# The tail of the kernel: the last two down-projections, the last four token tiles' final LayerNorm, residual add and store

A Trainium2 kernel in raw Bass, reviewed for correctness before it was run.

## The reference

~~~python
import numpy as np
import jax
import jax.numpy as jnp
def _softmax(x, axis=-1):
    return jax.nn.softmax(x, axis=axis)
def _gelu(x):
    return jax.nn.gelu(x, approximate=True)
def _silu(x):
    return jax.nn.silu(x)
def _sigmoid(x):
    return jax.nn.sigmoid(x)
def _layernorm(x, axis=-1, eps=1e-05):
    m = jnp.mean(x, axis=axis, keepdims=True)
    v = jnp.var(x, axis=axis, keepdims=True)
    return (x - m) / jnp.sqrt(v + eps)
def _scatter_add(tgt, idx, src, axis=0):
    return tgt.at[idx].add(src)
def _segment_sum(src, seg, n):
    return jax.ops.segment_sum(src, seg, n)
kernel_name = 'mk_sandwich_d1_jaxref_r8_b0f2b5'
def setup_inputs(seed: int=0):
    np.random.seed(seed)
    _w = jnp.asarray
    def _L0_attn_setup():
        import jax, jax.numpy as jnp
        import numpy as np
        D_MODEL = 256
        N_HEADS = 32
        N_KV_HEADS = 8
        HEAD_DIM = D_MODEL // N_HEADS
        N_GROUPS = N_HEADS // N_KV_HEADS
        THETA = 10000.0
        def _rope_tables(T, dim):
            inv_freq = 1.0 / THETA ** (jnp.arange(0, dim, 2, dtype=jnp.float32) / dim)
            t = jnp.arange(T, dtype=jnp.float32)
            freqs = jnp.outer(t, inv_freq)
            return (jnp.cos(freqs), jnp.sin(freqs))
        def _apply_rope(x, cos, sin):
            half = x.shape[-1] // 2
            x1, x2 = (x[..., :half], x[..., half:])
            c = cos[None, None, :, :]
            s = sin[None, None, :, :]
            return jnp.concatenate([x1 * c - x2 * s, x2 * c + x1 * s], axis=-1)
        key = jax.random.key(seed)
        ks = jax.random.split(key, 6)
        b, T = (2, 256)
        d = D_MODEL
        dkv = N_KV_HEADS * HEAD_DIM
        sc = 1.0 / np.sqrt(d)
        x = jax.random.normal(ks[0], (b, T, d), dtype=jnp.float32)
        Wq = jax.random.normal(ks[1], (d, d), dtype=jnp.float32) * sc
        Wk = jax.random.normal(ks[2], (d, dkv), dtype=jnp.float32) * sc
        Wv = jax.random.normal(ks[3], (d, dkv), dtype=jnp.float32) * sc
        Wo = jax.random.normal(ks[4], (d, d), dtype=jnp.float32) * sc
        b_out = jax.random.normal(ks[5], (d,), dtype=jnp.float32) * 0.01
        return {'x': x, 'Wq': Wq, 'Wk': Wk, 'Wv': Wv, 'Wo': Wo, 'b_out': b_out}
    _L0_attn_in = _L0_attn_setup()
    def _L0_ffn_setup():
        import jax, jax.numpy as jnp
        import numpy as np
        E, TOPK, H, I, NSH = (8, 2, 256, 640, 2)
        B, S = (2, 128)
        key = jax.random.key(seed)
        ks = jax.random.split(key, 8)
        sc = 0.02
        return {'x': jax.random.normal(ks[0], (B, S, H), dtype=jnp.float32), 'w_router': jax.random.normal(ks[1], (E, H), dtype=jnp.float32), 'wg': jax.random.normal(ks[2], (E, I, H), dtype=jnp.float32) * sc, 'wu': jax.random.normal(ks[3], (E, I, H), dtype=jnp.float32) * sc, 'wd': jax.random.normal(ks[4], (E, H, I), dtype=jnp.float32) * sc, 'sg': jax.random.normal(ks[5], (NSH, I, H), dtype=jnp.float32) * sc, 'su': jax.random.normal(ks[6], (NSH, I, H), dtype=jnp.float32) * sc, 'sd': jax.random.normal(ks[7], (NSH, H, I), dtype=jnp.float32) * sc}
    _L0_ffn_in = _L0_ffn_setup()
    _d = {'L0_attn_x': _L0_attn_in['x'], 'L0_attn_Wq': _L0_attn_in['Wq'], 'L0_attn_Wk': _L0_attn_in['Wk'], 'L0_attn_Wv': _L0_attn_in['Wv'], 'L0_attn_Wo': _L0_attn_in['Wo'], 'L0_attn_b_out': _L0_attn_in['b_out'], 'L0_ffn_w_router': _L0_ffn_in['w_router'], 'L0_ffn_wg': _L0_ffn_in['wg'], 'L0_ffn_wu': _L0_ffn_in['wu'], 'L0_ffn_wd': _L0_ffn_in['wd'], 'L0_ffn_sg': _L0_ffn_in['sg'], 'L0_ffn_su': _L0_ffn_in['su'], 'L0_ffn_sd': _L0_ffn_in['sd']}
    _x0 = _d['L0_attn_x']
    _d['L0_attn_x'] = jax.random.normal(jax.random.fold_in(jax.random.key(seed), 1), (8, 256, 256), dtype=_x0.dtype)
    del _x0
    return _d
def reference(L0_attn_x, L0_attn_Wq, L0_attn_Wk, L0_attn_Wv, L0_attn_Wo, L0_attn_b_out, L0_ffn_w_router, L0_ffn_wg, L0_ffn_wu, L0_ffn_wd, L0_ffn_sg, L0_ffn_su, L0_ffn_sd):
    def _L0_attn_ref(x, Wq, Wk, Wv, Wo, b_out):
        import jax, jax.numpy as jnp
        import numpy as np
        D_MODEL = 256
        N_HEADS = 32
        N_KV_HEADS = 8
        HEAD_DIM = D_MODEL // N_HEADS
        N_GROUPS = N_HEADS // N_KV_HEADS
        THETA = 10000.0
        def _rope_tables(T, dim):
            inv_freq = 1.0 / THETA ** (jnp.arange(0, dim, 2, dtype=jnp.float32) / dim)
            t = jnp.arange(T, dtype=jnp.float32)
            freqs = jnp.outer(t, inv_freq)
            return (jnp.cos(freqs), jnp.sin(freqs))
        def _apply_rope(x, cos, sin):
            half = x.shape[-1] // 2
            x1, x2 = (x[..., :half], x[..., half:])
            c = cos[None, None, :, :]
            s = sin[None, None, :, :]
            return jnp.concatenate([x1 * c - x2 * s, x2 * c + x1 * s], axis=-1)
        b, T, d = x.shape
        hd = HEAD_DIM
        q = (x @ Wq).reshape(b, T, N_HEADS, hd).transpose(0, 2, 1, 3)
        k = (x @ Wk).reshape(b, T, N_KV_HEADS, hd).transpose(0, 2, 1, 3)
        v = (x @ Wv).reshape(b, T, N_KV_HEADS, hd).transpose(0, 2, 1, 3)
        cos, sin = _rope_tables(T, hd)
        q = _apply_rope(q, cos, sin)
        k = _apply_rope(k, cos, sin)
        qg = q.reshape(b, N_KV_HEADS, N_GROUPS, T, hd)
        scores = jnp.einsum('bkgtd,bksd->bkgts', qg, k) / jnp.sqrt(jnp.asarray(hd, x.dtype))
        causal = jnp.tril(jnp.ones((T, T), dtype=bool))
        scores = jnp.where(causal[None, None, None, :, :], scores, jnp.asarray(-jnp.inf, x.dtype))
        attn = jax.nn.softmax(scores, axis=-1)
        ctx = jnp.einsum('bkgts,bksd->bkgtd', attn, v)
        ctx = ctx.reshape(b, N_HEADS, T, hd).transpose(0, 2, 1, 3).reshape(b, T, d)
        return ctx @ Wo + b_out
    def _L0_ffn_ref(x, w_router, wg, wu, wd, sg, su, sd):
        import jax, jax.numpy as jnp
        import numpy as np
        E, TOPK, H, I, NSH = (8, 2, 256, 640, 2)
        B, S = (2, 128)
        b, s, h = x.shape
        xt = x.reshape(-1, h)
        T = xt.shape[0]
        logits = jnp.einsum('th,eh->te', xt.astype(jnp.float32), w_router.astype(jnp.float32))
        scores = jax.nn.sigmoid(logits)
        topk_w, topk_i = jax.lax.top_k(scores, TOPK)
        topk_w = topk_w / jnp.sum(topk_w, axis=-1, keepdims=True)
        comb = jnp.zeros((T, E), dtype=xt.dtype)
        comb = comb.at[jnp.arange(T)[:, None], topk_i].add(topk_w.astype(xt.dtype))
        gate = jax.nn.silu(jnp.einsum('th,eih->tei', xt, wg))
        up = jnp.einsum('th,eih->tei', xt, wu)
        expert_out = jnp.einsum('tei,ehi->teh', gate * up, wd)
        out = jnp.einsum('te,teh->th', comb, expert_out)
        sgate = jax.nn.silu(jnp.einsum('th,jih->tji', xt, sg))
        sup = jnp.einsum('th,jih->tji', xt, su)
        out = out + jnp.einsum('tji,jhi->th', sgate * sup, sd)
        return out.reshape(b, s, h)
    x = L0_attn_x
    x = x + _layernorm(_L0_attn_ref(_layernorm(x, axis=-1), L0_attn_Wq, L0_attn_Wk, L0_attn_Wv, L0_attn_Wo, L0_attn_b_out), axis=-1)
    x = x + _layernorm(_L0_ffn_ref(_layernorm(x, axis=-1), L0_ffn_w_router, L0_ffn_wg, L0_ffn_wu, L0_ffn_wd, L0_ffn_sg, L0_ffn_su, L0_ffn_sd), axis=-1)
    return x
_drawn_inputs = setup_inputs
def setup_inputs(seed=0):
    import zlib
    import numpy as np
    out = dict(_drawn_inputs(seed))
    spreads = {}
    factors = {}
    for name, (base, spread) in spreads.items():
        noise = np.random.default_rng([zlib.crc32(name.encode()), seed]).standard_normal(out[name].shape)
        drawn = base * np.exp(spread * noise) if base else spread * noise
        out[name] = jnp.asarray(drawn.astype(out[name].dtype))
    for name, factor in factors.items():
        out[name] = (out[name] * factor).astype(out[name].dtype)
    return out
~~~

## The kernel before

This version passed the check below.

Parts that the change does not touch are left out, as marked.

~~~python
from contextlib import ExitStack
import concourse.bass as bass
from concourse import mybir
F32 = mybir.dt.float32
F32R = mybir.dt.float32r
BF16 = mybir.dt.bfloat16
U32 = mybir.dt.uint32
ALU = mybir.AluOpType
ACT = mybir.ActivationFunctionType
AXX = mybir.AxisListType.X
P = 128
NB = 8
NT = 16
NG = 8
NE = 8
IC = 5
TG = 4
SUB = (2 * NT * P + NE * (P - 1)) // P
WIDE = (SUB - NE + 1) // 2
SLIM = SUB - 2 * WIDE
UNITS = [u for _, u in sorted([((2 * k + 1) / (2 * WIDE), (2 * k, 2)) for k in range(WIDE)] +
                              [((2 * j + 1) / (2 * SLIM), (2 * WIDE + j, 1)) for j in range(SLIM)])]
NK = len(UNITS)
DENSE = TG * IC
CHUNKS = [(0, c % IC, 1) for c in range(DENSE)]
for k in range(NK):
    CHUNKS += [(k + 1, m, 1) for m in range(IC)] if UNITS[k][1] == 2 else [(k + 1, 0, 2), (k + 1, 2, 2), (k + 1, 4, 1)]
LAST = len(CHUNKS)
CHUNKS += [(NK + 1, c % IC, 1) for c in range(DENSE)]
NC = len(CHUNKS)
AHEAD = 20000
PIECES = ((0, 2), (2, 4), (4, 5))
EPS = 1e-5
LEAD = 7
START = -24
LAGS = (8, 12)
LAG = 16
EARLY = 55
SOON = 16
SHARED = 8
WARM = {"mean": (12,), "f_qkv": (0, 0, 0, 34), "early": (14, 5, 4, 3, 3, 3, 3), "late": (6,)}
JOIN = 64
LAST4 = NT - 4
SCALE = 8 ** -0.5
NEVER = -1e30
FRONT = {"f_stats": -96, "f_dev": -93, "f_qkv": -78, "f_taken": -78, "f_rope": -74, "f_first": -69, "f_second": -67, "f_third":
# ... lines 47 to 51 left out
BACK = {"b_turn": 46, "b_turned": 45, "b_out": 53, "b_taken": 54, "b_dev": 55, "b_add": 57, "b_stats2": 61, "b_dev2": 63,
        "b_norm2": 66, "b_turn2": 70, "b_high": 69, "b_low": 68, "b_route": 75, "b_kept": 73}
ORDER = "x a 2 b d l s1 s0 m0 s2 w m1 v t V m2 m3 s3 T W"
PICKS = ((0, 14), (14, 2))
TAILS = (3, 2, 1, 2, 2, 3, 1, 1, 3, 3, 1, 2, 1, 3)
RANK, TOKEN, ROWS0 = 11, 17, 19.0
PICK = {3: [(0, 0)], 4: [(0, 1)], 5: [(0, 2), (0, 3), (0, 4)], 6: [(0, 5), (0, 6)], 7: [(0, 7), (0, 8)], 8: [(0, 9), (1, 0), (1,
        1)], 9: [(1, 2), (1, 3), (1, 4), (1, 5), (1, 6), (1, 7), (1, 8), (1, 9)]}
CHOOSE = {9: [0], 10: [1, 2, 3, 4, 5, 6, 7, 8], 12: [9, 10, 11, 12], 13: [13, 14], 14: [15], 15: [16, 17, 18, 19],
          17: [20, 21], 18: [22]}
def sequence(c):
    return CHUNKS[c][0]
def first_of(q):
    return [c[0] for c in CHUNKS].index(q)
def narrow(c):
    return DENSE <= c < LAST and UNITS[sequence(c) - 1][1] == 1
def wide_of(c):
    return 128 * CHUNKS[c][2] if narrow(c) else 256 if DENSE <= c < LAST else 512
def ends(c):
    return CHUNKS[c][1] + CHUNKS[c][2] == IC
def user(q, m):
# ... lines 73 to 95 left out
def plan():
# ... lines 97 to 165 left out
    for c in range(NC + 4):
# ... lines 167 to 188 left out
        if rows and narrow(c):
            out.append(("xt", sequence(c)))
        out.extend(("split", q, m) for q, m in pieces.get(c, ()))
        if c < NC and not narrow(c):
            out.append(("hh", c))
        if c + 0.5 == ROWS0:
            out.append(("xt", 0))
        if rows and not narrow(c):
            out.append(("xt", sequence(c)))
        if 2 <= c < NC + 2:
            out.append(("down", c - 2))
            if LAST <= c - 2 < NC - 1 and ends(c - 2):
                tg = (c - 2 - LAST) // IC
                stats.extend(range(4 * tg, 4 * tg + 4))
        out.extend(("pick", p, k) for p, k in PICK.get(c, ()))
        out.extend(("choose", k) for k in CHOOSE.get(c, ()))
        if LAST + 4 <= c < LAST + 2 + NT:
            m = c - LAST - 2
            out.extend(("mix", i) for i in ((2 * m - 4, 2 * m - 3) if m < 4 else (m,)))
        if c < NC + 1:
            out.extend(("finish", i) for i in done)
            done = stats[:2]
            stats = stats[2:]
            out.extend(("o_stats", i) for i in done)
        elif c == NC + 1:
            for t in range(4):
                out.append(("last", LAST4 + t))
            out.extend(("finish", LAST4 + t) for t in range(4))
    return out
def banks(stages):
    use, after, lates, pair, count, ring, crossed = {}, {}, {}, {}, [0] * 8, [3, 4, 5, 6], 0
    for s in stages:
        if s[0] == "ring":
            ring = list(s[1])
        elif s[0] in ("mean", "f_qkv", "early", "late", "turn", "back", "b_turn", "b_out", "b_turn2", "b_route"):
            n = 2 if s[0] == "late" else 1
            b = min((b for b in ring if b + n - 1 in ring), key=lambda b: max(ring.index(b + m) for m in range(n)))
# ... lines 226 to 242 left out
            b = s[1] % 4
            count[b] += 1
            use[s] = (b, count[b])
        elif s[0] in ("rank", "token", "xt", "cross"):
            b = 6 + crossed % 2
            crossed += 1
            count[b] += 1
            use[s] = (b, count[b])
        elif s[0] == "down" and CHUNKS[s[1]][1] == 0:
            for b in (4 + sequence(s[1]) % 2,) if DENSE <= s[1] < LAST else (4, 5):
                count[b] += 1
                use["down", s[1], b] = (b, count[b])
    return use, after, lates
class Waits:
    def __init__(self, eng):
        self.eng, self.known = eng, {}
    def wait_ge(self, sem, value):
        if value > self.known.get(sem, 0):
            self.eng.wait_ge(sem, value)
            self.known[sem] = value
def build(nc, x, xt, wqkv, wo, bout, wr, wsh, wa, wb, wc, rope, cf32, cbf, crf, out):
    ctx = ExitStack()
    with ctx:
        def sem(name):
            return ctx.enter_context(nc.semaphore(name))
        def sb(name, shape, dt, stack=ctx):
            return stack.enter_context(nc.sbuf_tensor(name, shape, dt))
        PS = ctx.enter_context(nc.psum_tensor("PS", [P, 4096], F32))
# ... lines 271 to 274 left out
        XT = sb("XT", [P, 2, NT * P], F32, first)
        first.close()
        XH = sb("XH", [P, 2, NT * P], F32R)
        XL = sb("XL", [P, 2, NT * P], F32R)
        RAW0 = sb("RAW0", [P, 3840], F32)
        BN = sb("BN", [P, 51, 6], F32)
        MV = sb("MV", [P, 51, 2], F32)
        VE = sb("VE", [P, 48], F32)
        RS = sb("RS", [P, 48], F32)
        mhalf = sb("mhalf", [P, 1], F32)
        CF = sb("CF", [P, 512], F32)
        identf = CF[:, 0:128]
        LT = CF[:, 128:192]
# ... lines 288 to 293 left out
        CR = sb("CR", [P, 256], BF16)
        ES = sb("ES", [P, NT, NE], F32)
        CMB = sb("CMB", [P, NT, NE], F32)
        WRF = sb("WRF", [P, 16], F32)
        WRX = sb("WRX", [P, 2, 2, 8], F32R)
        behind = ExitStack()
        CTX = sb("CTX", [P, 2, 2, 256], F32, behind)
        CTT = sb("CTT", [P, 2, 256], F32, behind)
        YY = sb("YY", [P, 2, 256], F32, behind)
        BO = sb("BO", [P, 256], F32, behind)
        WO = sb("WO", [P, 2, 256], F32, behind)
        BB = sb("BB", [1, 3, 256], BF16, behind)
        BR = sb("BR", [1, 2, 256], F32, behind)
        B3 = sb("B3", [P, 256], BF16, behind)
        ones3 = sb("ones3", [P, 128], BF16, behind)
        EW = sb("EW", [P, NT, 2 * NE], F32, behind)
# ... lines 310 to 315 left out
        QC = ab("QC", [P, 2, 32, 64], BF16)
        KC = ab("KC", [P, 2, NG, 2, 64], BF16)
        WQ = ab("WQ", [P, 2, 384], F32)
        ROPE = ab("ROPE", [P, 2, 16], F32)
        mean = ab("mean", [P, P], F32)
        RQ = ab("RQ", [P, 2, 384], F32)
        RA = ab("RA", [P, 2, 320], F32)
        RB = ab("RB", [P, 2, 320], F32)
        RR = ab("RR", [P, 2, 320], F32)
        RT = ab("RT", [P, 2, 320], F32)
        QT = ab("QT", [P, 3, 16, 256], BF16)
        KT = ab("KT", [P, 3, NG, 256], BF16)
        VZ = ab("VZ", [P, 4, 2, 4, 96], F32)
        YC = ab("YC", [P, 2, 256], F32)
        RC = ab("RC", [P, 2, 8], F32)
        NMT = ab("NMT", [48, 2, 256], BF16)
        NM = ab("NM", [P, 2, 2, 16], F32)
        NR = ab("NR", [P, 2, 16], F32)
        NBF = ab("NBF", [P, 2, 48], BF16)
        PF = ab("PF", [P, 3, 1536], F32)
        CB = ab("CB", [P, 166], BF16)
# ... lines 337 to 339 left out
        WH = [sb("WH0", [P, 3840], F32R)]
        WL = [sb("WL0", [P, 3840], F32R)]
        SS = sb("SS", [P, 2, 512], F32)
        HF = sb("HF", [P, 2, 512], F32)
        HH = sb("HH", [P, 4, 512], F32R)
        HL = sb("HL", [P, 4, 512], F32R)
        ACC = sb("ACC", [P, NT, 256], F32)
        early = ExitStack()
        RK = sb("RK", [P, 3, 1024], F32, early)
        E46 = sb("E46", [P, 2 * NT, SUB], BF16, early)
        OHV = sb("OHV", [P, 2 * NT, 2, SUB], BF16, early)
        ALO = sb("ALO", [P, 2 * NT, P], BF16, early)
        early.close()
        late = ExitStack()
        YG = sb("YG", [P, NT - 1, 2, 256], F32, late)
        late.close()
        RAW = [RAW0, RAW1]
        WH.append(sb("WH1", [P, 3840], F32R))
        WL.append(sb("WL1", [P, 3840], F32R))
        SG = sb("SG", [P, 3, 128], F32)
        SM = sb("SM", [P, 2, 16], F32)
        SELB = sb("SELB", [P, NT, NE], BF16)
        CNT = sb("CNT", [P, 8], F32)
        C64 = sb("C64", [P, 2, 8, 8], F32)
        NBK = sb("NBK", [P, 2, 8], F32)
        BASE = sb("BASE", [P, 2, 8], F32)
        CUM = sb("CUM", [P, 2, 8], F32)
        FST = sb("FST", [P, 2], F32)
        BACK1 = sb("BACK1", [P, 3, 8], F32)
        SL = sb("SL", [P, NT, NE], F32)
        EQ = sb("EQ", [P, NT, NE], F32)
        SAB = sb("SAB", [P, 2, NT], F32)
        SUMS = sb("SUMS", [P, NT], F32)
        WAB = sb("WAB", [P, 2, NT], F32)
        SIDX = sb("SIDX", [P, 2 * NT], U32)
        LOU = sb("LOU", [P, 2, 2 * NT], U32)
        LOF = sb("LOF", [P, 2, 2 * NT], F32)
        IDS = sb("IDS", [P, 2 * SUB], F32)
        XIDX = sb("XIDX", [P, SUB], U32)
        GE = sb("GE", [P, 2, NK, NE], F32)
        EB = sb("EB", [P, 2, NK], F32)
        WIDX = sb("WIDX", [P, NK], U32)
        XG = sb("XG", [P, 2, 2, 256], F32)
        XGH = sb("XGH", [P, 2, 512], F32R)
        XGL = sb("XGL", [P, 2, 512], F32R)
        YO = sb("YO", [P, 2, 2, 256], F32)
        XN2 = nc.dram_tensor("xn2", (NT * P, 256), F32, kind="Internal").ap()
        YS = nc.dram_tensor("ys", (SUB * P, 256), F32, kind="Internal").ap()
# ... lines 388 to 391 left out
        d_nm = [sem(f"d_nm{a}") for a in range(2)]
        d_cf, d_wq, d_rp, d_cb, d_wo, d_bo, d_wr, d_cr, d_out = (
            sem(n) for n in ("d_cf", "d_wq", "d_rp", "d_cb", "d_wo", "d_bo", "d_wr", "d_cr", "d_out"))
        d_raw = [[sem(f"d_raw{r}{k}") for k in range(3)] for r in range(2)]
        d_sh = [sem(f"d_sh{k}") for k in range(3)]
        d_xn, d_xg, d_ys = ([sem(f"{n}{k}") for k in range(2)] for n in ("d_xn", "d_xg", "d_ys"))
        d_yg = [sem(f"d_yg{i}") for i in range(NT)]
        picked = [sem(f"picked{k}") for k in range(2)]
        dn4, l_acc, o_z = sem("dn4"), sem("l_acc"), sem("o_z")
        zero, bare = sem("zero"), sem("bare")
        wo_s, wo_c, d_b3 = sem("wo_s"), sem("wo_c"), sem("d_b3")
        f_st, f_mv, f_ve, f_rs = (sem(n) for n in ("f_st", "f_mv", "f_ve", "f_rs"))
        d_xt = [sem(f"d_xt{b}") for b in range(NB)]
        centred = sem("centred")
        b_y, b_ve, b_rs, b_x1 = (sem(n) for n in ("b_y", "b_ve", "b_rs", "b_x1"))
        c_st, c_mv, c_ve, c_rs, c_x2, c_xh, c_nb = (sem(n) for n in ("c_st", "c_mv", "c_ve", "c_rs", "c_x2", "c_xh", "c_nb"))
        o_st, o_mv, o_ve, o_rs, o_n, o_y = (sem(n) for n in ("o_st", "o_mv", "o_ve", "o_rs", "o_n", "o_y"))
        r_a, r_r = sem("r_a"), sem("r_r")
        q_1, q_2, q_3, q_4 = (sem(f"q_{k}") for k in range(1, 5))
# ... lines 411 to 419 left out
        def parts_of(i):
            T = i % 2
            r = RQ[:, T, :]
            return (T, r, VZ[:, (i // 2) % 4, T, :, :].rearrange("p a (m x) -> p a m x", x=48), r[:, 320:384].rearrange("p (a m d) -> p a m d", m=2, d=8),
# ... lines 424 to 426 left out
                    KC[:, T, :, :, :].rearrange("p h u (s d) -> p h u s d", d=8))
        def dense(c):
            return not DENSE <= c < LAST
        def both(c, src):
# ... lines 431 to 443 left out
        def lowered(e, c):
            if c >= 0 and narrow(c):
                read(e, ("cross", c))
            elif c >= 0:
                e.wait_ge(h_lo, sum(not narrow(k) for k in range(c + 1)))
        def turned_in(e, i):
            e.wait_ge(d_q[i % 2], 16 * (i // 2 + 1))
# ... lines 451 to 461 left out
        def _(eng):
# ... lines 463 to 547 left out
            def up(c):
                q, ic, n = CHUNKS[c]
                hi, lo = WH[q % 2], WL[q % 2]
                if c < 2:
                    e.wait_ge(expd, 64)
                e.wait_ge(w_lo, IC * q + ic + n)
                if dense(c):
                    tg = (c if c < DENSE else c - LAST) // IC
# ... lines 556 to 591 left out
                                t = mm(o, l[:, at:at + 128], r, k6 == 0 and m == 0, k6 == 5)
                                k6 += 1
                t.then_inc(full[b], 1)
            def cross(c):
                mixed(e, c)
                b = take(("cross", c))
                for i in range(CHUNKS[c][2]):
                    t = eng.transpose(bank(b, 128 * i, 128 * i + 128), HF[:, c % 2, 128 * i:128 * i + 128], identf)
                t.then_inc(full[b], 1)
            def down(c):
                q, ic, n = CHUNKS[c]
                hi, lo = WH[q % 2], WL[q % 2]
                e.wait_ge(h_hi, c + 1)
                lowered(e, c)
                parts = n if narrow(c) else 4 if dense(c) else 2
                for k in range(parts):
                    b = 4 + k // 2 if dense(c) else 4 + q % 2
                    lies = 0 if narrow(c) else k % 2
                    at = 768 * (ic + k) + 512 if narrow(c) else 768 * ic + 512
                    begins = ic == 0 and (k == 0 if narrow(c) else lies == 0)
                    if begins:
                        take(("down", c, b))
                    o = bank(b, 256 * lies, 256 * lies + 256)
                    for m, (l, r) in enumerate(((HH, hi), (HH, lo), (HL, hi))):
                        t = mm(o, l[:, c % 4, 128 * k:128 * k + 128], r[:, at:at + 256], begins and m == 0, ends(c) and m == 2)
                    if c == NC - 1 and k % 2:
                        t.then_inc(dn4, 1)
                if c < NC - 1:
                    t.then_inc(dn, 1)
            def ranks():
                e.wait_ge(picked[0], 10)
                e.wait_ge(picked[1], 10)
                e.wait_ge(d_cr, 16)
                c = take(("rank", 0))
                mm(bank(c, 0, 128), CR[:, 0:128], SELB[:, :, :], True)
                for t in range(NT - 1):
                    mm(bank(c, 8 * t + 8, 128).rearrange("p (t e) -> p t e", e=8), CR[:, 128:256],
# ... lines 629 to 651 left out
            for s in stages:
# ... lines 653 to 714 left out
                            t = mm(bank(c, 0, 16), a[:, k, 128 * i:128 * i + 128], WRX[:, k, :, :].rearrange("p a e -> p (a e)"),
                                   k == 0 and a is XH, k == 1 and a is XL)
                    t.then_inc(full[c], 1)
                elif what == "up":
                    up(i)
                elif what == "cross":
                    cross(i)
                elif what == "down":
                    down(i)
                elif what == "ring" and s[1][0] == 6:
                    e.wait_ge(ev, 32)
                elif what == "rank":
                    ranks()
                elif what == "token":
                    tokens()
                elif what == "xt":
                    turn_block(i)
        @block.scalar
        def _(eng):
# ... lines 734 to 739 left out
            for s in stages:
# ... lines 741 to 745 left out
                if what == "f_taken":
# ... lines 747 to 749 left out
                    e.wait_ge(v_1, i - 1)
                    eng.activation(RQ[:, i % 2, :], bank(c, 0, 384), ACT.Copy, scale=RS[:, i:i + 1]).then_inc(free[c], 1)
                elif what == "k_first":
                    T, r, vb, v, R, Rt, Q, K = parts_of(i)
# ... lines 754 to 767 left out
                elif what == "k_twice":
                    T = i % 2
# ... lines 770 to 776 left out
                elif what == "exp":
                    e.wait_ge(scored, 2 * i + 2)
                    e.wait_ge(pv, i - 2)
                    eng.activation(PF[:, i % 3, :], PS[:, 0:1536], ACT.Exp, scale=SCALE).then_inc(expd, 1)
                elif what == "weighed":
                    h = i
# ... lines 783 to 795 left out
                elif what == "b_norm2":
                    e.wait_ge(c_nb, i + 1)
                    eng.activation(YY[:, i % 2, :], X1[:, i, :], ACT.Identity, bias=BN[:, 16 + i, 1:2], scale=RS[:, 32 + i:33 + i]).then_inc(c_x2, 1)
                elif what == "b_high":
                    made(e, ("b_turn2", i))
# ... lines 801 to 819 left out
                elif what == "up":
# ... lines 821 to 824 left out
                    ss = SS[:, i % 2, 0:n].rearrange("p (i f) -> p i f", f=128) if narrow(i) else SS[:, i % 2, 0:n]
                    eng.activation(ss, both(i, bank(b))[0], ACT.Silu).then_inc(free[b] if dense(i) else silu, 1)
                elif what == "hh":
                    n = wide_of(i)
# ... lines 829 to 840 left out
                    copy(XGH[:, i % 2, 0:n], bank(c, 0, n)).then_inc(x_hi, 1)
                elif what == "down" and not dense(i) and ends(i):
                    q = sequence(i) - 1
                    n = UNITS[q][1]
                    b, k = use["down", first_of(q + 1), 4 + sequence(i) % 2]
                    e.wait_ge(dn, i + 1)
                    if q >= 2:
                        e.wait_ge(d_ys[q % 2], 16 * (q // 2))
                    copy(YO[:, q % 2, 0:n, :].rearrange("p q d -> p (q d)"), bank(b, 0, 256 * n)).then_inc(free[b], 1)
                elif what == "pick" and s[2] == 1:
                    t0, n = PICKS[i]
                    e.wait_ge(picked[i], 1)
                    es = ES[:, t0:t0 + n, :].rearrange("p t e -> p (t e)")
                    eng.activation(es, es, ACT.Exp, scale=-1.0).then_inc(picked[i], 1)
        @block.vector
        def _(eng):
            e = Waits(eng)
            eng.memset(VZ[:, :, :, :, :], 0.0).then_inc(bare, 1)
            eng.memset(ones3[:, :], 0.0).then_inc(bare, 1)
# ... lines 860 to 866 left out
            def rope_part(i):
                T, r, vb, v, R, Rt, Q, K = parts_of(i)
                qk = r[:, 0:320].rearrange("p (h x d) -> p h x d", x=2, d=4)
                C = ROPE[:, T, 0:8].unsqueeze(1).broadcast_to([P, 40, 8])
                S = ROPE[:, T, 8:16].unsqueeze(1).broadcast_to([P, 40, 8]).rearrange("p h (x d) -> p h x d", d=4)
# ... lines 872 to 875 left out
                eng.tensor_tensor(rb[:, :, 0, :], qk[:, :, 1, :], S[:, :, 0, :], ALU.mult)
                eng.tensor_tensor(rb[:, :, 1, :], qk[:, :, 0, :], S[:, :, 1, :], ALU.mult).then_inc(r_a, 1)
            def first(i):
                T, r, vb, v, R, Rt, Q, K = parts_of(i)
                e.wait_ge(r_a, i + 1)
                eng.tensor_tensor(RR[:, T, :], RA[:, T, :], RB[:, T, :], ALU.add).then_inc(r_r, 1)
                e.wait_ge(r_r, i + 1)
                e.wait_ge(zero, 4)
# ... lines 884 to 916 left out
            def divide(k):
# ... lines 918 to 925 left out
                eng.tensor_tensor(CTX[:, b % 2, :, 64 * a:64 * a + 64].rearrange("p t (h d) -> p t h d", d=8), src[:, :, :, 0:8],
                                  RC[:, :, :].unsqueeze(3).broadcast_to([P, 2, 8, 8]), ALU.mult).then_inc(free[c], 1)
            def prepare(k):
                if k < 3:
# ... lines 930 to 932 left out
                    e.wait_ge(wo_s, 2 * k + 1)
                    eng.bn_aggr(MV[:, 48 + k, :], BN[:, 48 + k, :]).then_inc(wo_s, 1)
                    e.wait_ge(wo_s, 2 * k + 2)
                    eng.tensor_scalar(src[:, :], src[:, :], MV[:, 48 + k, 0:1], None, ALU.subtract, ALU.bypass).then_inc(wo_c, 1)
                elif k == 3:
                    e.wait_ge(wo_c, 3)
# ... lines 939 to 986 left out
            def places():
                te = "p (t e) -> p t e"
                c, n = use["rank", 0]
                rank = bank(c, 0, 128).rearrange(te, e=8)
                eng.scalar_tensor_tensor(out=CUM[:, :, :], in0=BASE[:, :, :], scalar=1.0 / 256, in1=NBK[:, :, :], op0=ALU.mult, op1=ALU.add).then_inc(lay, 1)
                eng.tensor_scalar(BACK1[:, 0, :], NBK[:, 0, :], 256.0, None, ALU.mult, ALU.bypass)
                eng.tensor_scalar(BACK1[:, 1, :], BASE[:, 1, :], 0.5, None, ALU.mult, ALU.bypass).then_inc(lay, 1)
                eng.tensor_tensor(SL[:, :, :], rank, BASE[:, 0, :].unsqueeze(1).broadcast_to([P, NT, NE]), ALU.add)
                e.wait_ge(lay, 3)
                eng.tensor_scalar(FST[:, 0:1], CUM[:, 0, 7:8], 2.0, float(SUB - NE), ALU.mult, ALU.max).then_inc(lay, 1)
                eng.tensor_tensor(EQ[:, :, :], rank, BACK1[:, 0, :].unsqueeze(1).broadcast_to([P, NT, NE]), ALU.is_ge).then_inc(free[c], 1)
                eng.scalar_tensor_tensor(out=BACK1[:, 2, :], in0=CUM[:, 0, :], scalar=-256.0, in1=BACK1[:, 1, :], op0=ALU.mult, op1=ALU.add).then_inc(lay, 1)
                e.wait_ge(lay, 4)
                eng.tensor_scalar(FST[:, 1:2], FST[:, 0:1], 128.0, None, ALU.mult, ALU.bypass).then_inc(lay, 1)
                e.wait_ge(lay, 6)
                eng.tensor_scalar(CUM[:, 1, :], CUM[:, 1, :], FST[:, 0:1], None, ALU.add, ALU.bypass)
                eng.tensor_scalar(BACK1[:, 1, :], BACK1[:, 2, :], FST[:, 1:2], None, ALU.add, ALU.bypass).then_inc(lay, 1)
                e.wait_ge(lay, 7)
                e.wait_ge(free[c], n)
# ... lines 1006 to 1010 left out
            def choose(k):
# ... lines 1012 to 1069 left out
                elif k == 13:
                    eng.tensor_tensor(GE[:, :, :, :], units.rearrange("p (w k) -> p w k", w=2).unsqueeze(3).broadcast_to([P, 2, NK, NE]),
                                      CUM[:, :, :].unsqueeze(2).broadcast_to([P, 2, NK, NE]), ALU.is_ge)
                    eng.tensor_tensor(EQ[:, :, :], EQ[:, :, :], CMB[:, :, :], ALU.mult).then_inc(rt, 1)
                    e.wait_ge(rt, 14)
                    eng.tensor_reduce(EB[:, :, :], GE[:, :, :, :], AXX, ALU.add).then_inc(rs_, 1)
                    e.wait_ge(rs_, 3)
                    eng.scalar_tensor_tensor(out=EB[:, 0, :], in0=EB[:, 0, :], scalar=NE - 0.5, in1=EB[:, 0, :], op0=ALU.is_lt, op1=ALU.mult).then_inc(rs_, 1)
                    e.wait_ge(rs_, 4)
                    eng.tensor_tensor(EB[:, 0, :], EB[:, 0, :], EB[:, 1, :], ALU.add).then_inc(rs_, 1)
                    e.wait_ge(rs_, 5)
                    eng.tensor_scalar(EB[:, 0, :], EB[:, 0, :], float(NE - 1), float(P), ALU.min, ALU.mult).then_inc(rs_, 1)
                    e.wait_ge(rs_, 6)
                    t = eng.tensor_scalar(WIDX[:, :], EB[:, 0, :], pcol, None, ALU.add, ALU.bypass)
# ... lines 1084 to 1098 left out
            def up(c):
# ... lines 1100 to 1103 left out
                else:
                    e.wait_ge(silu, c - DENSE + 1)
                e.wait_ge(full[b], k)
                e.wait_ge(h_hi, c - 1)
                lowered(e, c - 2)
                hf, ss = HF[:, c % 2, 0:n], SS[:, c % 2, 0:n]
                if narrow(c):
                    hf, ss = (a.rearrange("p (i f) -> p i f", f=128) for a in (hf, ss))
                eng.tensor_tensor(hf, ss, both(c, bank(b))[1], ALU.mult).then_inc(free[b], 1)
            def combine(c):
                tg = (c if c < DENSE else c - LAST) // IC
                e.wait_ge(dn, c + 1)
                for q in (2, 3, 0, 1) if c == DENSE - 1 else range(4):
# ... lines 1117 to 1121 left out
                    else:
                        e.wait_ge(ymix, 2 * i + 2)
                        t = eng.tensor_tensor(ACC[:, i, :], o, ACC[:, i, :], ALU.add)
                    if q % 2:
                        t.then_inc(free[b], 1)
            def mix(i):
# ... lines 1128 to 1132 left out
                for k in range(2):
                    e.wait_ge(ymix, 2 * i + k)
                    eng.scalar_tensor_tensor(out=ACC[:, i, :], in0=YG[:, i % (NT - 1), k, :], scalar=WAB[:, k, i:i + 1], in1=ACC[:, i, :],
                                             op0=ALU.mult, op1=ALU.add).then_inc(ymix, 1)
            for s in stages:
                what, i = s[0], s[1]
# ... lines 1139 to 1143 left out
                elif what == "f_stats":
                    e.wait_ge(d_x[i // 2], 16)
                    eng.bn_stats(BN[:, i, :], X1[:, i, :]).then_inc(f_st, 1)
                elif what == "f_dev":
                    e.wait_ge(f_st, i + 1)
                    eng.bn_aggr(MV[:, i, :], BN[:, i, :]).then_inc(f_mv, 1)
                elif what == "f_rope":
                    rope_part(i)
# ... lines 1152 to 1165 left out
                elif what == "b_add":
                    e.wait_ge(b_rs, i + 1)
                    e.wait_ge(b_y, i + 1)
                    eng.scalar_tensor_tensor(out=X1[:, i, :], in0=YY[:, i % 2, :], scalar=RS[:, 16 + i:17 + i], in1=X1[:, i, :],
                                             op0=ALU.mult, op1=ALU.add).then_inc(b_x1, 1)
                elif what == "b_stats2":
                    e.wait_ge(b_x1, i + 1)
                    eng.bn_stats(BN[:, 32 + i, :], X1[:, i, :]).then_inc(c_st, 1)
                elif what == "b_dev2":
                    e.wait_ge(c_st, i + 1)
                    eng.bn_aggr(MV[:, 32 + i, :], BN[:, 32 + i, :]).then_inc(c_mv, 1)
                elif what == "b_low":
                    c, k = use["b_turn2", i]
# ... lines 1179 to 1183 left out
                elif what == "split":
                    q, m = s[1], s[2]
                    c = slice(768 * m, 768 * m + 768)
                    e.wait_ge(w_hi, IC * q + m + 1)
                    eng.tensor_tensor(WL[q % 2][:, c], RAW[raw_of(q)][:, c], WH[q % 2][:, c].bitcast(F32), ALU.subtract).then_inc(w_lo, 1)
                elif what == "pick" and s[2] != 1:
# ... lines 1190 to 1214 left out
                elif what == "o_stats":
                    q = i % 4
                    b, k = use["down", LAST + IC * (i // 4), 4 + q // 2]
                    e.wait_ge(free[b], k)
                    eng.bn_stats(BN[:, i, :], ACC[:, i, :]).then_inc(o_st, 1)
                    e.wait_ge(o_st, i + 1)
                    eng.bn_aggr(MV[:, i, :], BN[:, i, :]).then_inc(o_mv, 1)
                elif what == "last":
                    t = i - LAST4
                    b = use["down", NC - IC, 4 + t // 2][0]
                    if t % 2 == 0:
                        e.wait_ge(dn4, t // 2 + 1)
                        for u in range(2):
                            e.wait_ge(ymix, 2 * (i + u) + 2)
                            eng.tensor_tensor(ACC[:, i + u, :], bank(b, 256 * u, 256 * u + 256), ACC[:, i + u, :], ALU.add).then_inc(l_acc, 1)
                    e.wait_ge(l_acc, t + 1)
                    eng.bn_stats(BN[:, i, :], ACC[:, i, :]).then_inc(o_st, 1)
                    e.wait_ge(o_st, i + 1)
                    eng.bn_aggr(MV[:, i, :], BN[:, i, :]).then_inc(o_mv, 1)
                    if i >= NT - 2:
                        e.wait_ge(o_mv, i + 1)
                        eng.tensor_scalar(ACC[:, i, :], ACC[:, i, :], MV[:, i, 0:1], None, ALU.subtract, ALU.bypass).then_inc(l_acc, 1)
                elif what == "finish":
                    e.wait_ge(o_rs, i + 1)
                    if i < NT - 2:
                        normed(ACC[:, i, :], ACC[:, i, :], i).then_inc(o_n, 1)
                    else:
                        e.wait_ge(l_acc, i - NT + 7)
                        eng.scalar_tensor_tensor(out=X1[:, i, :], in0=ACC[:, i, :], scalar=RS[:, i:i + 1], in1=X1[:, i, :],
                                                 op0=ALU.mult, op1=ALU.add).then_inc(o_z, 1)
        @block.gpsimd
        def _(eng):
            e = Waits(eng)
            eng.memset(mean[:, :], 1.0 / 256).then_inc(zero, 1)
            eng.memset(mhalf[:, :], -0.5)
            eng.memset(QC[:, :, :, 48:64], 0.0).then_inc(zero, 1)
            eng.memset(KC[:, :, :, :, 48:64], 0.0).then_inc(zero, 1)
# ... lines 1252 to 1259 left out
            def deviation(i, ve, rs, k):
                eng.tensor_scalar(VE[:, i:i + 1], MV[:, i, 1:2], EPS, None, ALU.add, ALU.bypass).then_inc(ve, 1)
                e.wait_ge(ve, k + 1)
                eng.tensor_tensor(RS[:, i:i + 1], VE[:, i:i + 1], mhalf[:, :], ALU.pow).then_inc(rs, 1)
            def neg(m, part):
                src = NM[:, m % 2, :, :].rearrange("p t (i a) -> p t a i", a=2)
# ... lines 1266 to 1282 left out
            def weights(q, k):
# ... lines 1284 to 1287 left out
                else:
                    e.wait_ge(w_lo, IC * (q - 2 if q > 2 else 0) + hi)
                eng.indirect_dma_start(RAW[raw_of(q)][:, 768 * lo:768 * hi], None, (wa, wb, wc)[k],
                                       bass.IndirectOffsetOnAxis(ap=WIDX[:, q - 1:q], axis=0)).then_inc(d_raw[q % 2][k], 16)
# ... lines 1292 to 1301 left out
            def results(i):
                e.wait_ge(d_ys[0], 16 * ((NK + 1) // 2))
                e.wait_ge(d_ys[1], 16 * (NK // 2))
                e.wait_ge(dn, LAST)
                if i == NT - 1:
                    e.wait_ge(ymix, 2)
                for k in range(2):
                    eng.indirect_dma_start(YG[:, i % (NT - 1), k, :], None, YS,
# ... lines 1310 to 1316 left out
            for s in stages:
# ... lines 1318 to 1331 left out
                elif what == "b_dev":
                    read(e, ("b_out", i))
                    eng.tensor_scalar(VE[:, 16 + i:17 + i], BN[:, 16 + i, 0:1], 1.0 / 256, EPS, ALU.mult, ALU.add).then_inc(b_ve, 1)
                    e.wait_ge(b_ve, i + 1)
                    eng.tensor_tensor(RS[:, 16 + i:17 + i], VE[:, 16 + i:17 + i], mhalf[:, :], ALU.pow).then_inc(b_rs, 1)
                elif what == "b_dev2":
                    e.wait_ge(c_mv, i + 1)
                    deviation(32 + i, c_ve, c_rs, i)
                    e.wait_ge(c_rs, i + 1)
                    eng.tensor_scalar(BN[:, 16 + i, 1:2], MV[:, 32 + i, 0:1], RS[:, 32 + i:33 + i], -1.0, ALU.mult, ALU.mult).then_inc(c_nb, 1)
                elif s == ("choose", 13):
                    for k in range(3):
# ... lines 1344 to 1352 left out
                    block_rows(i + 2)
                elif what == "mix" and i == 0:
                    for t in range(4):
                        results(t)
                elif what == "mix" and i < NT - 3:
                    results(i + 3)
                elif what in ("o_stats", "last"):
                    e.wait_ge(o_mv, i + 1)
                    deviation(i, o_ve, o_rs, i)
                elif what == "finish" and i < NT - 2:
                    e.wait_ge(o_n, i + 1)
                    eng.tensor_tensor(X1[:, i, :], X1[:, i, :], ACC[:, i, :], ALU.add).then_inc(o_y, 1)
        @block.sync
        def _(eng):
            e = Waits(eng)
            def load_x(b):
                eng.dma_start(X1[:, 2 * b:2 * b + 2, :],
                              x[256 * b:256 * b + 256, :].rearrange("(t p) d -> p t d", p=P)).then_inc(d_x[b], 16)
            def load_xt(b):
# ... lines 1372 to 1386 left out
            def shared(j, q, k):
                lo, hi = PIECES[k]
                if q:
                    e.wait_ge(w_lo, IC * (NK - 1) + hi)
                eng.dma_start(RAW[raw_of(q)][:, 768 * lo:768 * hi], wsh[j, :, 768 * lo:768 * hi]).then_inc(d_sh[k], 16)
            for s in stages:
# ... lines 1393 to 1426 left out
                elif what == "down" and not dense(i) and ends(i):
                    q = sequence(i) - 1
                    u, n = UNITS[q]
                    b, k = use["down", first_of(q + 1), 4 + sequence(i) % 2]
                    e.wait_ge(free[b], k)
                    eng.dma_start(YS[P * u:P * (u + n), :].rearrange("(q p) d -> p q d", p=P), YO[:, q % 2, 0:n, :]).then_inc(d_ys[q % 2], 16)
                elif what == "split" and i == NK - 1 and s[2] == 4:
                    for k in range(3):
                        shared(1, NK + 1, k)
                elif what == "finish":
                    if i < NT - 2:
                        e.wait_ge(o_y, i + 1)
                    else:
                        e.wait_ge(o_z, i - NT + 3)
                    eng.dma_start(out[128 * i:128 * i + 128, :], X1[:, i, :]).then_inc(d_out, 16)
            eng.wait_ge(d_out, 16 * NT)
def _constants():
    import numpy as np
    inv = np.float32(1.0) / np.float32([1.0, 10.0, 100.0, 1000.0])
    ang = (np.arange(256, dtype=np.float32)[:, None] * inv[None, :]).astype(np.float32).astype(np.float64)
    c, s = np.cos(ang), np.sin(ang)
    rope = np.concatenate([c, c, -s, s], 1).astype(np.float32)
    rope = np.ascontiguousarray(rope.reshape(2, 128, 16).transpose(1, 0, 2))
# ... lines 1450 to 1454 left out
    cf[:, 321:353] = np.tile(np.arange(16), 2)
# ... lines 1456 to 1462 left out
    cb = np.concatenate([np.eye(128), np.tile(np.triu(np.full((32, 32), NEVER), 1), (4, 1)), own < j, np.where(own == j, NEVER, 0)], 1)
# ... lines 1464 to 1467 left out
def kernel(L0_attn_x, L0_attn_Wq, L0_attn_Wk, L0_attn_Wv, L0_attn_Wo, L0_attn_b_out, L0_ffn_w_router,
# ... lines 1469 to 1498 left out
    for name, a in data.items():
        a = np.ascontiguousarray(a)
        arrays["in_" + name] = a
        args.append(nc.dram_tensor("in_" + name, a.shape, mybir.dt.from_np(a.dtype), kind="ExternalInput").ap())
    args.append(nc.dram_tensor("out_0", (2048, 256), F32, kind="ExternalOutput").ap())
# ... lines 1504 to 1507 left out
~~~

## The change

The change shortens the end of the kernel. The last shared-expert token group gives each of its four tiles its own PSUM bank, and the last two chunks are issued tile by tile, so the vector engine can start on a finished tile while the tensor engine works on the next. The closing LayerNorm of tiles 12 to 14 becomes one scale-and-bias activation on the scalar engine plus a residual add on the vector engine. Tile 15 keeps the fused form and is stored from the scalar engine's DMA queue.

~~~diff
--- before.py
+++ after.py
@@ -194,9 +194,11 @@
         if c + 0.5 == ROWS0:
             out.append(("xt", 0))
         if rows and not narrow(c):
             out.append(("xt", sequence(c)))
-        if 2 <= c < NC + 2:
+        if c == NC:
+            out.append(("ends", 0))
+        elif 2 <= c < NC:
             out.append(("down", c - 2))
             if LAST <= c - 2 < NC - 1 and ends(c - 2):
                 tg = (c - 2 - LAST) // IC
                 stats.extend(range(4 * tg, 4 * tg + 4))
@@ -212,9 +214,11 @@
             out.extend(("o_stats", i) for i in done)
         elif c == NC + 1:
             for t in range(4):
                 out.append(("last", LAST4 + t))
-            out.extend(("finish", LAST4 + t) for t in range(4))
+                if t:
+                    out.append(("scale", LAST4 + t - 1))
+            out.extend(("finish", i) for i in (LAST4, LAST4 + 1, NT - 1, LAST4 + 2))
     return out
 def banks(stages):
     use, after, lates, pair, count, ring, crossed = {}, {}, {}, {}, [0] * 8, [3, 4, 5, 6], 0
     for s in stages:
@@ -248,9 +252,9 @@
             crossed += 1
             count[b] += 1
             use[s] = (b, count[b])
         elif s[0] == "down" and CHUNKS[s[1]][1] == 0:
-            for b in (4 + sequence(s[1]) % 2,) if DENSE <= s[1] < LAST else (4, 5):
+            for b in (4 + sequence(s[1]) % 2,) if DENSE <= s[1] < LAST else (4, 5, 6, 7) if s[1] == NC - IC else (4, 5):
                 count[b] += 1
                 use["down", s[1], b] = (b, count[b])
     return use, after, lates
 class Waits:
@@ -397,8 +401,9 @@
         d_xn, d_xg, d_ys = ([sem(f"{n}{k}") for k in range(2)] for n in ("d_xn", "d_xg", "d_ys"))
         d_yg = [sem(f"d_yg{i}") for i in range(NT)]
         picked = [sem(f"picked{k}") for k in range(2)]
         dn4, l_acc, o_z = sem("dn4"), sem("l_acc"), sem("o_z")
+        l_nb, l_n = sem("l_nb"), sem("l_n")
         zero, bare = sem("zero"), sem("bare")
         wo_s, wo_c, d_b3 = sem("wo_s"), sem("wo_c"), sem("d_b3")
         f_st, f_mv, f_ve, f_rs = (sem(n) for n in ("f_st", "f_mv", "f_ve", "f_rs"))
         d_xt = [sem(f"d_xt{b}") for b in range(NB)]
@@ -597,27 +602,28 @@
                 b = take(("cross", c))
                 for i in range(CHUNKS[c][2]):
                     t = eng.transpose(bank(b, 128 * i, 128 * i + 128), HF[:, c % 2, 128 * i:128 * i + 128], identf)
                 t.then_inc(full[b], 1)
-            def down(c):
+            def down(c, tiles=None):
                 q, ic, n = CHUNKS[c]
                 hi, lo = WH[q % 2], WL[q % 2]
                 e.wait_ge(h_hi, c + 1)
                 lowered(e, c)
                 parts = n if narrow(c) else 4 if dense(c) else 2
-                for k in range(parts):
-                    b = 4 + k // 2 if dense(c) else 4 + q % 2
-                    lies = 0 if narrow(c) else k % 2
+                for k in range(parts) if tiles is None else tiles:
+                    apart = c >= NC - IC
+                    b = 4 + k if apart else 4 + k // 2 if dense(c) else 4 + q % 2
+                    lies = 0 if narrow(c) or apart else k % 2
                     at = 768 * (ic + k) + 512 if narrow(c) else 768 * ic + 512
                     begins = ic == 0 and (k == 0 if narrow(c) else lies == 0)
                     if begins:
                         take(("down", c, b))
                     o = bank(b, 256 * lies, 256 * lies + 256)
                     for m, (l, r) in enumerate(((HH, hi), (HH, lo), (HL, hi))):
                         t = mm(o, l[:, c % 4, 128 * k:128 * k + 128], r[:, at:at + 256], begins and m == 0, ends(c) and m == 2)
-                    if c == NC - 1 and k % 2:
+                    if c == NC - 1:
                         t.then_inc(dn4, 1)
-                if c < NC - 1:
+                if c < NC - 1 and k == parts - 1:
                     t.then_inc(dn, 1)
             def ranks():
                 e.wait_ge(picked[0], 10)
                 e.wait_ge(picked[1], 10)
@@ -720,8 +726,14 @@
                 elif what == "cross":
                     cross(i)
                 elif what == "down":
                     down(i)
+                elif what == "ends":
+                    down(NC - 2, (0, 1))
+                    down(NC - 1, (0, 1))
+                    for t in (2, 3):
+                        down(NC - 2, (t,))
+                        down(NC - 1, (t,))
                 elif what == "ring" and s[1][0] == 6:
                     e.wait_ge(ev, 32)
                 elif what == "rank":
                     ranks()
@@ -846,8 +858,14 @@
                     e.wait_ge(dn, i + 1)
                     if q >= 2:
                         e.wait_ge(d_ys[q % 2], 16 * (q // 2))
                     copy(YO[:, q % 2, 0:n, :].rearrange("p q d -> p (q d)"), bank(b, 0, 256 * n)).then_inc(free[b], 1)
+                elif what == "scale":
+                    e.wait_ge(l_nb, i - LAST4 + 1)
+                    eng.activation(ACC[:, i, :], ACC[:, i, :], ACT.Identity, bias=VE[:, i:i + 1], scale=RS[:, i:i + 1]).then_inc(l_n, 1)
+                elif what == "finish" and i == NT - 1:
+                    e.wait_ge(o_z, 3)
+                    eng.dma_start(out[128 * i:128 * i + 128, :], X1[:, i, :]).then_inc(d_out, 16)
                 elif what == "pick" and s[2] == 1:
                     t0, n = PICKS[i]
                     e.wait_ge(picked[i], 1)
                     es = ES[:, t0:t0 + n, :].rearrange("p t e -> p (t e)")
@@ -1220,27 +1238,32 @@
                     e.wait_ge(o_st, i + 1)
                     eng.bn_aggr(MV[:, i, :], BN[:, i, :]).then_inc(o_mv, 1)
                 elif what == "last":
                     t = i - LAST4
-                    b = use["down", NC - IC, 4 + t // 2][0]
-                    if t % 2 == 0:
-                        e.wait_ge(dn4, t // 2 + 1)
-                        for u in range(2):
-                            e.wait_ge(ymix, 2 * (i + u) + 2)
-                            eng.tensor_tensor(ACC[:, i + u, :], bank(b, 256 * u, 256 * u + 256), ACC[:, i + u, :], ALU.add).then_inc(l_acc, 1)
+                    b = use["down", NC - IC, 4 + t][0]
+                    e.wait_ge(dn4, t + 1)
+                    e.wait_ge(ymix, 2 * i + 2)
+                    eng.tensor_tensor(ACC[:, i, :], bank(b, 0, 256), ACC[:, i, :], ALU.add).then_inc(l_acc, 1)
                     e.wait_ge(l_acc, t + 1)
                     eng.bn_stats(BN[:, i, :], ACC[:, i, :]).then_inc(o_st, 1)
                     e.wait_ge(o_st, i + 1)
                     eng.bn_aggr(MV[:, i, :], BN[:, i, :]).then_inc(o_mv, 1)
-                    if i >= NT - 2:
+                    if i == NT - 1:
                         e.wait_ge(o_mv, i + 1)
                         eng.tensor_scalar(ACC[:, i, :], ACC[:, i, :], MV[:, i, 0:1], None, ALU.subtract, ALU.bypass).then_inc(l_acc, 1)
+                elif what == "scale":
+                    e.wait_ge(o_rs, i + 1)
+                    eng.tensor_scalar(VE[:, i:i + 1], MV[:, i, 0:1], RS[:, i:i + 1], -1.0, ALU.mult, ALU.mult).then_inc(l_nb, 1)
                 elif what == "finish":
-                    e.wait_ge(o_rs, i + 1)
-                    if i < NT - 2:
+                    if i < LAST4:
+                        e.wait_ge(o_rs, i + 1)
                         normed(ACC[:, i, :], ACC[:, i, :], i).then_inc(o_n, 1)
+                    elif i < NT - 1:
+                        e.wait_ge(l_n, i - LAST4 + 1)
+                        eng.tensor_tensor(X1[:, i, :], X1[:, i, :], ACC[:, i, :], ALU.add).then_inc(o_z, 1)
                     else:
-                        e.wait_ge(l_acc, i - NT + 7)
+                        e.wait_ge(o_rs, NT)
+                        e.wait_ge(l_acc, 5)
                         eng.scalar_tensor_tensor(out=X1[:, i, :], in0=ACC[:, i, :], scalar=RS[:, i:i + 1], in1=X1[:, i, :],
                                                  op0=ALU.mult, op1=ALU.add).then_inc(o_z, 1)
         @block.gpsimd
         def _(eng):
@@ -1358,9 +1381,9 @@
                     results(i + 3)
                 elif what in ("o_stats", "last"):
                     e.wait_ge(o_mv, i + 1)
                     deviation(i, o_ve, o_rs, i)
-                elif what == "finish" and i < NT - 2:
+                elif what == "finish" and i < LAST4:
                     e.wait_ge(o_n, i + 1)
                     eng.tensor_tensor(X1[:, i, :], X1[:, i, :], ACC[:, i, :], ALU.add).then_inc(o_y, 1)
         @block.sync
         def _(eng):
@@ -1432,13 +1455,13 @@
                     eng.dma_start(YS[P * u:P * (u + n), :].rearrange("(q p) d -> p q d", p=P), YO[:, q % 2, 0:n, :]).then_inc(d_ys[q % 2], 16)
                 elif what == "split" and i == NK - 1 and s[2] == 4:
                     for k in range(3):
                         shared(1, NK + 1, k)
-                elif what == "finish":
-                    if i < NT - 2:
+                elif what == "finish" and i < NT - 1:
+                    if i < LAST4:
                         e.wait_ge(o_y, i + 1)
                     else:
-                        e.wait_ge(o_z, i - NT + 3)
+                        e.wait_ge(o_z, 4 if i == NT - 2 else i - LAST4 + 1)
                     eng.dma_start(out[128 * i:128 * i + 128, :], X1[:, i, :]).then_inc(d_out, 16)
             eng.wait_ge(d_out, 16 * NT)
 def _constants():
     import numpy as np
~~~

## The check

The check is the build for the chip, then a run in the instruction-level simulator with its race detector on. The run must end, and the outputs must be finite and agree with the reference within bounds. The ways it can end:

A. it passes
B. a data race: two accesses to the same memory (SBUF, PSUM or DRAM) that nothing orders, a PSUM bank conflict among them
C. a semaphore race: a wait that different increments can meet, or an increment or clear that is not ordered with a wait and can change what the wait sees
D. deadlock or hang: instructions wait on each other for ever, whether the build finds the cycle, the simulator stops, or the run times out
E. NaN or inf turns up in an output or on the way
F. wrong values: finite, but they differ from the reference by more than the check allows
G. a read of memory that was never written or still holds another tile's data, or an access out of bounds
H. the build refuses the kernel: no space, an operand or instruction that the hardware rules do not allow, or a check of the builder such as low-precision accumulation
I. the chip stops the program with an error

## The review, before the run

The constants are SUB=39, WIDE=16, SLIM=7, NK=23, LAST=121 and NC=141. The last group is chunks 136..140, and the ("down", c) stages now stop at 138. "ends" covers 139 and 140.

**PSUM banks 4..7 (highest risk).**
- `banks` registers `(4, 5, 6, 7)` at stage ("down", 136), which still exists. `down` takes all four, because `lies` is 0 for every k when `apart` holds, so `begins` is true for each tile at ic 0. Each bank gets its own start flag.
- Banks 6 and 7 also serve the early ring, rank, token, xt and cross. The visible late users, xt and cross, belong to the routed units, which end before LAST.
- The down path never increments `full[6]` or `full[7]`, which would matter only to a later user that counts `full`. None is visible.
- `take` is not shown. It should wait for the previous user's `free`, as it does for banks 4 and 5.
- `last` reads `bank(b, 0, 256)` of bank 4+t, which matches the writes. Columns 256..511 are neither written nor read. While the vector engine reads bank 4, the PE writes banks 5 to 7.

**dn4 and dn.**
- `dn4` rises once per tile of chunk 140, in order 0, 1, 2, 3. `last` waits for t+1.
- `dn` rises only when `k == parts - 1`. For chunk 139 that is tile 3, so the total stays 140.
- `down(NC - 1, (0, 1))` needs `h_hi` 141 before chunk 139 finishes. HH and HL have four slots, so hh(140) needs only chunk 136, meaning `dn` 137. By then `dn` reaches 139 unaided. There is no cycle.

**l_acc, o_st, o_mv, o_rs.**
- `l_acc` goes 1..4 by the adds, then 5 by the mean subtraction of tile 15. The waits are t+1 and 5.
- o_stats leaves `o_st` and `o_mv` at 12. The four `last` stages bring both to 16, and GpSimd brings `o_rs` to 16 in the same order.
- `ymix` is waited at 2i+2, at most 32, which mix(15) supplies.

**scale (tiles 12..14).**
- VE[:, i] is first GpSimd's variance plus eps. The vector engine overwrites it after `o_rs >= i+1`, and that increment sits on the pow that reads VE, so the reuse is ordered. MV is ready because GpSimd waited for `o_mv`.
- The scalar engine waits for `l_nb` 1, 2, 3, raised in that order. RS reaches it transitively through `o_rs` and `l_nb`.
- ACC[i] is rewritten in place. bn_stats finished reading it, because the vector engine waited for `o_st`.
- The result is ACC·rs − mean·rs, which is LayerNorm. b_norm2 already uses Identity with column bias and scale.

**finish and stores.**
- The order is 12, 13, 15, 14, so `o_z` becomes 1, 2, 3, 4. Sync waits 1, 2, and 4 for tile 14. The scalar engine waits 3 for tile 15.
- `l_n` is waited at 1, 2, 3. The scalar engine issues all three scales before its `o_z` wait, so there is no deadlock.
- GpSimd and `o_y` now cover 0..11 consistently: `i < LAST4` appears in the vector, GpSimd and sync branches.
- `d_out` receives 15 stores from sync and one from scalar, 256 in all. Its only wait is `16 * NT`, so no subset of increments can meet it.

**Skipped stages.** Dropping ("down", 139) and ("down", 140) removes nothing visible elsewhere. The visible scalar and sync down branches need `not dense(i)`. The stats list already excluded chunk 140. A vector combine for chunk 140 would have duplicated `last`, so none should depend on that stage.

**Build.** There are two more semaphores. The declarations shown, plus an allowance for the hidden lines, come to roughly 150, under the 256 on the core that the Trainium skill's main guide states, of which some are reserved. The scalar queue is a hardware DMA queue, and the store is a plain copy with no cast.

**Least trust:** the handover of banks 6 and 7 from the last xt/cross to `take(("down", c, b))`, since `take` and the releasing lines are not shown. Repeated earlier uses of those banks already rely on one `free` per use.

A 88%, B 4%, C 2%, D 2%, E 0.5%, F 1.5%, G 0.5%, H 1%, I 0.5%

Forecast: A.

## The result

The version passed the check.

## An earlier try

An earlier version of this change failed with a data race:

~~~text
PsumBankConflict: PSUM bank conflict (core 0): DVE READ(PS) and the earlier PE WRITE(PS) both use PSUM bank 4, partitions 0-31, and nothing orders them: the earlier instruction is PE instruction #5237 and engine DVE is only synchronized with PE instructions through #5234. Two engines may not access one 2048-byte PSUM bank within the same 32-partition quadrant at the same time, reads included and whether or not their bytes overlap (here partitions 0-127 on PE and 0-127 on DVE): the bank is one single-ported RAM per partition and the hardware does not arbitrate. On trn2 the NEFF runs to completion and NRT reports TRAINIUM_NC_ERROR_TYPE_PSUM_COLLISION (NRT_EXEC_COMPLETED_WITH_ERR, code 1004), a colliding read can return corrupted data and a colliding Activation or DVE write is mostly dropped; measured for every pairing of a PE write, an Activation read or write and a DVE read or write in one block, clean across quadrants and across banks. Order the two with a semaphore wait, or put them on different banks. (neuron-cc's scheduler fences such pairs, in a pass concourse does not run; Tile serializes the accesses to each PSUM bank.)
[cut]
~~~

From that version to this one:

~~~diff
--- before.py
+++ after.py
@@ -247,19 +247,19 @@
             b = s[1] % 4
             count[b] += 1
             use[s] = (b, count[b])
         elif s[0] in ("rank", "token", "xt", "cross"):
             b = 6 + crossed % 2
             crossed += 1
             count[b] += 1
             use[s] = (b, count[b])
         elif s[0] == "down" and CHUNKS[s[1]][1] == 0:
-            for b in (4 + sequence(s[1]) % 2,) if DENSE <= s[1] < LAST else (4, 5):
+            for b in (4 + sequence(s[1]) % 2,) if DENSE <= s[1] < LAST else (4, 5, 6, 7) if s[1] == NC - IC else (4, 5):
                 count[b] += 1
                 use["down", s[1], b] = (b, count[b])
     return use, after, lates
 class Waits:
     def __init__(self, eng):
         self.eng, self.known = eng, {}
     def wait_ge(self, sem, value):
         if value > self.known.get(sem, 0):
             self.eng.wait_ge(sem, value)
@@ -604,20 +604,21 @@
                     t = eng.transpose(bank(b, 128 * i, 128 * i + 128), HF[:, c % 2, 128 * i:128 * i + 128], identf)
                 t.then_inc(full[b], 1)
             def down(c, tiles=None):
                 q, ic, n = CHUNKS[c]
                 hi, lo = WH[q % 2], WL[q % 2]
                 e.wait_ge(h_hi, c + 1)
                 lowered(e, c)
                 parts = n if narrow(c) else 4 if dense(c) else 2
                 for k in range(parts) if tiles is None else tiles:
-                    b = 4 + k // 2 if dense(c) else 4 + q % 2
-                    lies = 0 if narrow(c) else k % 2
+                    apart = c >= NC - IC
+                    b = 4 + k if apart else 4 + k // 2 if dense(c) else 4 + q % 2
+                    lies = 0 if narrow(c) or apart else k % 2
                     at = 768 * (ic + k) + 512 if narrow(c) else 768 * ic + 512
                     begins = ic == 0 and (k == 0 if narrow(c) else lies == 0)
                     if begins:
                         take(("down", c, b))
                     o = bank(b, 256 * lies, 256 * lies + 256)
                     for m, (l, r) in enumerate(((HH, hi), (HH, lo), (HL, hi))):
                         t = mm(o, l[:, c % 4, 128 * k:128 * k + 128], r[:, at:at + 256], begins and m == 0, ends(c) and m == 2)
                     if c == NC - 1:
                         t.then_inc(dn4, 1)
@@ -1232,22 +1233,22 @@
                 elif what == "o_stats":
                     q = i % 4
                     b, k = use["down", LAST + IC * (i // 4), 4 + q // 2]
                     e.wait_ge(free[b], k)
                     eng.bn_stats(BN[:, i, :], ACC[:, i, :]).then_inc(o_st, 1)
                     e.wait_ge(o_st, i + 1)
                     eng.bn_aggr(MV[:, i, :], BN[:, i, :]).then_inc(o_mv, 1)
                 elif what == "last":
                     t = i - LAST4
-                    b = use["down", NC - IC, 4 + t // 2][0]
+                    b = use["down", NC - IC, 4 + t][0]
                     e.wait_ge(dn4, t + 1)
                     e.wait_ge(ymix, 2 * i + 2)
-                    eng.tensor_tensor(ACC[:, i, :], bank(b, 256 * (t % 2), 256 * (t % 2) + 256), ACC[:, i, :], ALU.add).then_inc(l_acc, 1)
+                    eng.tensor_tensor(ACC[:, i, :], bank(b, 0, 256), ACC[:, i, :], ALU.add).then_inc(l_acc, 1)
                     e.wait_ge(l_acc, t + 1)
                     eng.bn_stats(BN[:, i, :], ACC[:, i, :]).then_inc(o_st, 1)
                     e.wait_ge(o_st, i + 1)
                     eng.bn_aggr(MV[:, i, :], BN[:, i, :]).then_inc(o_mv, 1)
                     if i == NT - 1:
                         e.wait_ge(o_mv, i + 1)
                         eng.tensor_scalar(ACC[:, i, :], ACC[:, i, :], MV[:, i, 0:1], None, ALU.subtract, ALU.bypass).then_inc(l_acc, 1)
                 elif what == "scale":
                     e.wait_ge(o_rs, i + 1)
~~~

## Which parts matter

Each of these was run through the same check:

- the change without its part at lines 850 to 1229 (from `elif what == "pick" and s[2] == 1:`) of the kernel before: deadlocked ("DeadlockException: Deadlock detected! / simulate(): machine quiescent with 7 timeline(s) still parked — deadlock: /   core 0 I-10774: parked on SemWait { wait: SyncWait { sync_type: semaphore, id: 176, ant_name: Some("l_n"), wait_mode: sem_ge_imm, wait_value: Some(1), wait_reg: None }, receive_overhead_ns: 7 }")
- the change without its part at lines 1234 to 1440 (from `if i >= NT - 2:`) of the kernel before: failed with a data race ("RaceCondition: Single-core race (core 0) / READ(ACC) without proper synchronization with prior op WRITE(ACC) which is DVE instruction #1045, but this READ is only synchronized with DVE instructions through #1044. / Prior Instruction I-10772 : DVE TensorTensor wait:S[ymix]>=32 out=[dt.float32@ACC_set+3840:[[4096, 128], [1, 256]]] in=[dt.float32@PS_set+3584:[[4096, 128], [1, 256]], dt.float32@ACC_set+3840:[[4096, 128], [1, 256]]] op=AluOpType.add  update:S[l_acc]++1")

## Why

The riskiest place is PSUM at the tail, and the earlier try settles it. That try already raised `dn4` after every tile of chunk 140, but still put two tiles in one bank. In "ends", chunk 140 runs tile 0 and then tile 1 back to back. `dn4` therefore reaches 1 when tile 0 is done, and the vector engine may read bank 4 while the PE writes tile 1 into the same bank.

The message fits this. DVE was synchronized through PE #5234 and collided with #5237. Each tile issues three matmuls per chunk, from `enumerate(((HH, hi), (HH, lo), (HL, hi)))`, so #5235 to #5237 would be tile 1. That assumes one PE instruction per `mm`, whose body is not printed. The two tiles use disjoint columns, which does not help: the Trainium skill's page "PSUM — Partial Sum Buffer" counts a collision per bank and quadrant, disjoint columns included.

This version uses `b = 4 + k if apart`. After `dn4` reaches t+1, no later matmul writes bank 4+t, because the remaining work lies in the other banks. The kernel before was also safe, because it raised `dn4` only when `k % 2`, after both tiles of a bank.

The bank change needs its companions. `lies = 0 if narrow(c) or apart` makes `begins` true for each tile of chunk 136, so each bank gets its own `take` and its own start flag. Had `lies` stayed `k % 2`, banks 5 and 7 would have been taken and started by no tile (not run).

The second place is `l_acc`. The old code added tiles 14 and 15 as a pair (counts 3 and 4) before either subtraction, so `if i >= NT - 2` was safe. The adds now come one per `last`. With the old condition, tile 14's subtraction raises the count to 4 before tile 15's add. `e.wait_ge(l_acc, t + 1)` for tile 15 then passes early, and its `bn_stats` reads ACC too soon.

The run without the lines from `if i >= NT - 2:` shows this race. The unsynchronized write is the DVE add with `ymix` at 32 and ACC offset 3840, which is 15 × 256, so tile 15. The read is ordered only through #1044, the instruction before that add. That the reader is `bn_stats` follows from the counts; the message does not name it. With `if i == NT - 1:` the adds give 1 to 4 and the subtraction gives 5, which matches both waits.

The third place is the new chain between the vector and scalar engines. In stage order the vector engine raises `l_nb` for tiles 12 to 14 in "scale" and later waits on `l_n` in "finish". The scalar engine's "scale" lies between and raises `l_n`. The run without the scalar branches, which also put back the old paired adds in the vector engine's "last", parks on `l_n` at value 1, which is the vector engine's "finish" for tile 12. No instruction was left to raise it.

`o_z` rises in the order 12, 13, 15, 14. Sync waits 1, 2 and, for tile 14, 4. The scalar engine waits 3 for tile 15. The plain formula `i - LAST4 + 1` would give tile 14 a wait of 3, which tile 15's increment meets (not run).

`dn` stays right because only `k == parts - 1` raises it, so the split chunk 139 counts once.

Not settled: the handover of banks 6 and 7 rests on `take`, which is not printed. The pass covers it as a whole, but no run isolates it. No run isolates the VE reuse or the `o_z` order either. The removed parts each span several edits, so they show that the groups are needed, not every line.

## On a chip

The simulator pass does not show whether the tail is any faster on a chip. It also leaves open how close the scalar engine's scale-and-bias result comes there to what the kernel before computed for tiles 12 to 14; nothing shown measures either. The skill page "DMA: Bandwidth & Descriptors" says that issuing from a second engine saves only issue time, so moving tile 15's store to the scalar queue may gain little.

## The review in hindsight

The forecast of A was right. The deciding step was the bank argument: "While the vector engine reads bank 4, the PE writes banks 5 to 7." The earlier try failed on exactly that point, with two tiles in one bank, so the review closed the right suspicion with the right lines.

The count "`l_acc` goes 1..4 by the adds, then 5 by the mean subtraction of tile 15" is also correct, and the run without that part shows that it matters. The review verified the final numbers but did not say why `i >= NT - 2` had to become `i == NT - 1` once the adds were no longer paired. That is an omission in explanation and not an error.

The order of "finish" and the `o_z` values were traced correctly. Naming `take` as the least trusted place was fair, since its body is left out.

## What to carry to other kernels

When a signal is made finer so that a reader may start after one tile, check that everything the writer may still write before the read is done lies in another PSUM bank; different columns of the same bank and quadrant still collide. When paired steps on one counting semaphore are split into single steps, list every increment again in the new order, because an increment that used to come after a wait's target may now come before it and satisfy that wait. When a stage is handed to another engine, check that the producing branch and the waiting branch both exist and raise and wait in the same order.
